# One transformer layer over bracket depths with a top-2 expert mixture

A Trainium2 kernel in raw Bass, and a series of changes to it. Each change is traced through the code, then its result is given.

The kernel runs one program per engine inside `nc.Block()`, ordered only by semaphores. Levels are handled eight at a time: `one_block(0)` always runs, and the other blocks run under `If(more > 0)`. The tensor engine writes eight PSUM banks that change role during a block: attention sums, normalised rows, gate logits, expert products and expanded output. Expert products come in sixteen slots of two experts per block; the vector engine's `combine` scales each by its gate, adds it into `acc` and raises `y_read`, which lets the tensor engine reuse the bank. Finished rows are split into three parts, laid out by DMA into `rows`, expanded to tokens through `ps_o`, moved to `stage` and stored.

## The inputs

The reference program's inputs, by name, type and shape:

~~~text
x: int32 [64, 128]
L0_tok_level_emb: float32 [32, 256]
L0_attn_Wq: float32 [256, 256]
L0_attn_Wkv: float32 [512, 256]
L0_attn_Wproj: float32 [256, 256]
L0_attn_bproj: float32 [256]
L0_ffn_gate_w: float32 [8, 256]
L0_ffn_gate_b: float32 [8]
L0_ffn_expert_w: float32 [8, 256, 256]
L0_ffn_expert_b: float32 [8, 256]
~~~

## The kernel

This version passes the check below. Parts that the changes do not touch are left out, as marked.

~~~python
from contextlib import ExitStack
import concourse.bass as bass
from concourse import mybir
F32, F32R, BF16 = mybir.dt.float32, mybir.dt.float32r, mybir.dt.bfloat16
I8, I16, I32 = mybir.dt.int8, mybir.dt.int16, mybir.dt.int32
ALU = mybir.AluOpType
ACT = mybir.ActivationFunctionType
AX = mybir.AxisListType
B, N, C = 64, 128, 256
L, H, D = 32, 16, 16
E, K = 8, 2
SCALE_EMB, EPS = 0.15, 1e-5
OPEN, CLOSE = (40, 91, 123), (41, 93, 125)
QF = 16.0
LB = 8
NBLK = L // LB
NT = 4
G = B // NT
KC = C // 128
H4 = H // 4
PARTS = 3
PAIR = NT // 2
PAIRS = G // 2
YT = E // 2
SLOTS = NT * YT
LAG = 8
def layer_kernel(nc, x, emb, wqT, wkT, wvT, wpT, bproj, gwT, gb, ew, eb, out, lev_dram):
    ctx = ExitStack()
    with ctx:
        def sb(name, shape, dt=F32):
            return ctx.enter_context(nc.sbuf_tensor(name, shape, dt))
        def sem(name):
            return ctx.enter_context(nc.semaphore(name))
# ... lines 34 to 139 left out
        bank = [ctx.enter_context(nc.psum_tensor(f"bank{i}", [128, 512], F32)) for i in range(8)]
# ... lines 141 to 145 left out
        ps_deep = bank[5][0:1, 0:1]
        ps_cntT = bank[6][:, 0:B]
        ps_s = bank[0][:, 0:H * LB].rearrange("p (h l) -> p h l", h=H)
        ps_sum = bank[1][:, 0:B]
        ps_den = [bank[4 + i][:, :].rearrange("p (g l j) -> p g l j", g=NT, l=LB) for i in range(H4)]
        ps_z = [bank[2], bank[3]]
        ps_h = [bank[0], bank[1]]
        ps_xnT = [bank[4 + t][:, 0:C].rearrange("p (k r) -> p k r", k=KC) for t in range(NT)]
        ps_lg = bank[3][:, 0:NT * 2 * E].rearrange("p (t a e) -> p t a e", t=NT, a=2)
        ps_gT = bank[3][0:3 * E, :]
        ps_y = [bank[i] for i in (4, 5, 2)]
        ps_o = [bank[6], bank[7]]
        tok_in, emb_in, bp_in = sem("tok_in"), sem("emb_in"), sem("bp_in")
        w_in = {n: sem(f"w{n}_in") for n in "kqvp"}
        gw_in, gb_in, eb_in = sem("gw_in"), sem("gb_in"), sem("eb_in")
        ew_in = [sem(f"ew_in{n}") for n in range(YT)]
        lev_out, levB_in = sem("lev_out"), sem("levB_in")
        rows_in = [sem(f"rows_in{g}") for g in range(NT)]
        stored = sem("stored")
# ... lines 165 to 188 left out
        hb_high, gwh_ready = sem("hb_high"), sem("gwh_ready")
        z8_ready, xh_ready, exg_ready = sem("z8_ready"), sem("xh_ready"), sem("exg_ready")
        gateT_ready, act_staged, h1_ready = sem("gateT_ready"), sem("act_staged"), sem("h1_ready")
        q8k8_ready, v8_ready = sem("q8k8_ready"), sem("v8_ready")
        centred = sem("centred")
        xqT_ps, qk_ps, v_ps, levT_ps, cnt_ps, deep_ps = (sem(n) for n in (
            "xqT_ps", "qk_ps", "v_ps", "levT_ps", "cnt_ps", "deep_ps"))
        cntT_ps, sum_ps = sem("cntT_ps"), sem("sum_ps")
        s_ps, den_ps, z_ps, h1_ps, xnT_ps = (sem(n) for n in ("s_ps", "den_ps", "z_ps", "h1_ps", "xnT_ps"))
        lg_ps, gT_ps, bias_ps, y_ps, o_ps = (sem(n) for n in ("lg_ps", "gT_ps", "bias_ps", "y_ps", "o_ps"))
        W_ORDER = "kqvp"
        w_dram = {"k": wkT, "q": wqT, "v": wvT, "p": wpT}
        OUT_CHUNK = 4
        def by_act(n):
            g, q = divmod(n, PAIRS)
            return YT * g + q // 2 + LAG < SLOTS or q % 2 == 0
        def act_pairs(n):
            return sum(by_act(m) for m in range(n))
        DVE_FIRST = NT * PAIRS - act_pairs(NT * PAIRS)
        STORES_PER_PASS = B // OUT_CHUNK
        FIRST_ORDER = (0, 2, 1, 3, 4, 5, 6, 7)
        def y_bank(s):
            return (ps_y + ps_o)[s] if s < 5 else ps_y[(s - 5) % 3]
        block = ctx.enter_context(nc.Block())
        @block.sync
        def _(sp):
            sp.dma_start(tok[:, :], x).then_inc(tok_in, 16)
            for w in W_ORDER[0:2]:
                sp.dma_start(w_f[w][:, :, :], w_dram[w]).then_inc(w_in[w], 16)
            sp.dma_start(bp2[:, :], bproj.rearrange("(a c) -> a c", a=1).broadcast_to([64, C])).then_inc(bp_in, 16)
            for w in W_ORDER[2:4]:
                sp.dma_start(w_f[w][:, :, :], w_dram[w]).then_inc(w_in[w], 16)
            sp.dma_start(gw[:, :, :], gwT).then_inc(gw_in, 16)
            sp.dma_start(gbB[:, :], gb.rearrange("(a e) -> a e", a=1).broadcast_to([128, E])).then_inc(gb_in, 16)
            sp.dma_start(ebs[:, :], eb.rearrange("(a e) c -> a e c", a=1).broadcast_to([3, E, C])).then_inc(eb_in, 16)
            for n in range(2):
                sp.dma_start(ews[:, n, :, :], ew[:, n]).then_inc(ew_in[n], 16)
# ... lines 226 to 228 left out
            for g in range(NT):
                sp.dma_start(levB[32 * g:32 * g + 32, :],
                             lev_dram[G * g:G * (g + 1), :].rearrange("(a j) n -> a (j n)", a=1)
                             .broadcast_to([32, G * N])).then_inc(levB_in, 16)
            for n in range(2, YT):
                sp.wait_ge(ewl_ready, KC * (n - 1))
                sp.dma_start(ews[:, n % 2, :, :], ew[:, n]).then_inc(ew_in[n], 16)
            def relayout(blk, g):
                for part, ready in enumerate((row_high, row_mid, row_low)):
                    sp.wait_ge(ready, NT * blk + g + 1)
                    at = 32 * g + LB * part
                    sp.dma_start(rows[at:at + LB, :, :], row3[g % 2][:, part, :]).then_inc(rows_in[g], 16)
            def first_store():
                for i in range(2):
                    sp.wait_ge(act_staged, i + 1)
                    sp.dma_start(out[2 * i:2 * i + 2].rearrange("b n c -> n b c"), stage[:, 2 * i:2 * i + 2, :])\
                        .then_inc(stored, 16)
            def store(g, chunks, staged=True):
                for c in chunks:
                    b0 = G * g + OUT_CHUNK * c
                    if staged:
                        n = PAIRS * g + OUT_CHUNK // 2 * (c + 1)
                        sp.wait_ge(act_staged, act_pairs(n))
                        if n > act_pairs(n):
                            sp.wait_ge(dve_staged, n - act_pairs(n))
                    sp.dma_start(out[b0:b0 + OUT_CHUNK].rearrange("b n c -> n b c"),
                                 stage[:, b0:b0 + OUT_CHUNK, :]).then_inc(stored, 16)
            CHUNKS = G // OUT_CHUNK
# ... lines 257 to 265 left out
            store(NT - 1, range(CHUNKS))
            sp.wait_ge(deep_ready, 1)
            more = sp.value_load(deep[0:1, 0:1], min_val=0, max_val=B)
            with sp.If(more > 0):
# ... lines 270 to 278 left out
        def _(pool):
            p = nc.gpsimd
            p.iota(part_i[:, :], pattern=[[0, 1]], base=0, channel_multiplier=1).then_inc(part_ready, 1)
            p.iota(col[:, :], pattern=[[1, 128]], base=0, channel_multiplier=0,
                   allow_small_or_imprecise_dtypes=True).then_inc(col_ready, 1)
            p.memset(mhalf[:, :], -0.5).then_inc(pool_s, 1)
            p.iota(lev_table[:, :, :, :], pattern=[[0, NT], [1, L], [0, G]], base=0, channel_multiplier=0,
                   allow_small_or_imprecise_dtypes=True).then_inc(table_ready, 1)
            pool.wait_ge(pool_s, 1)
            pool.wait_ge(ve1_ready, 1)
            p.tensor_tensor(rs1[:, :], ve1[:, :], mhalf[0:L, :], ALU.pow).then_inc(rs1_ready, 1)
            pool.wait_ge(rs1_ready, 1)
            pool.wait_ge(bp_in, 16)
            p.tensor_tensor(hb[:, :], h0[:, :], bp2[:, :], ALU.add).then_inc(hb_sum, 1)
            pool.wait_ge(hb_high, 1)
            p.tensor_tensor(hbp[32:64, :], hb[32:64, :], hbp[32:64, :].bitcast(F32), ALU.subtract).then_inc(hb_low, 1)
            pool.wait_ge(hb_low, 1)
            def low_weights(n):
                pool.wait_ge(ewh_ready, n + 1)
                for k in range(KC):
                    p.tensor_tensor(ewl[:, n, k, :], ews[:, n % 2, k, :], ewh[:, n, k, :].bitcast(F32), ALU.subtract)\
                        .then_inc(ewl_ready, 1)
            for n in range(YT - 1):
                low_weights(n)
            def one_block(blk):
                for i in range(PAIR):
                    pool.wait_ge(ve2_ready, PAIR * blk + i + 1)
                    p.tensor_tensor(rs2[:, 2 * i:2 * i + 2], ve2[:, 2 * i:2 * i + 2], mhalf[:, :].broadcast_to([128, 2]),
                                    ALU.pow).then_inc(rs2_ready, 1)
                if isinstance(blk, int):
                    low_weights(YT - 1)
# ... lines 310 to 322 left out
            def quantise(n):
                w = W_ORDER[n]
                act.wait_ge(w_in[w], 16)
                a.activation(w_8[w][:, :, :], w_f[w][:, :, :], ACT.Copy, scale=QF).then_inc(w8_ready, 1)
                act.wait_ge(w8_ready, n + 1)
                a.activation(w_b[w][:, :, :], w_8[w][:, :, :], ACT.Copy, scale=1 / QF).then_inc(wb_ready, 1)
            def high_weights(n):
                act.wait_ge(ew_in[n], 16)
                a.activation(ewh[:, n, :, :], ews[:, n % 2, :, :], ACT.Copy).then_inc(ewh_ready, 1)
# ... lines 332 to 384 left out
                def move(g, pairs):
                    if not first:
                        return
                    for q in pairs:
                        if by_act(PAIRS * g + q):
                            act.wait_ge(o_ps, PAIRS * g + q + 1)
                            b0 = G * g + 2 * q
                            a.activation(stage[:, b0:b0 + 2, :].rearrange("p b c -> p (b c)"), ps_o[q % 2][:, :],
                                         ACT.Copy).then_inc(act_staged, 1)
# ... lines 394 to 406 left out
        def _(dve):
            v = nc.vector
            done = [0, 0]
            def mark(ins, blk=None):
                done[blk is not None] += 1
                ins.then_inc(dve_s, 1)
                return done[1] if blk is not None else done[0]
            def need(n, blk=None):
                dve.wait_ge(dve_s, n if blk is None else done[0] + STEPS * blk + n)
            def flat(c, n):
                return col[:, 0:c].rearrange("p (c a) -> p c a", a=1).broadcast_to([128, c, n])
            v.memset(zeros[:, :], 0.0)
# ... lines 419 to 435 left out
            v.tensor_scalar(is_low[:, :], part_f[0:3 * E, 5:6], 1.0, None, ALU.is_equal)
            v.tensor_scalar(ident[:, :], col[:, :], part_f[:, 0:1], None, ALU.is_equal).then_inc(ident_ready, 1)
            v.tensor_scalar(mask_q[:, :, :], flat(8, LB), part_f[:, 3:4], None, ALU.is_equal)
            v.tensor_scalar(mask_l[:, :, :], flat(LB, B), lev8[:, :], None, ALU.is_equal)
            v.tensor_scalar(sel_h[:, :, :], flat(H, L), part_f[:, 5:6], None, ALU.is_equal)
            dve.wait_ge(emb_in, 16)
            v.tensor_scalar(h0[:, :], emb2[:, :], SCALE_EMB, None, ALU.mult).then_inc(h0_ready, 1)
            dve.wait_ge(tok_in, 16)
            d1 = mark(v.tensor_scalar(delta[:, :], tok[:, :], float(OPEN[0]), float(1 - L), ALU.is_equal, ALU.add))
# ... lines 445 to 452 left out
            need(s2)
            v.tensor_scalar(ve1[:, :], mv1[:, 1:2], EPS, QF ** -2, ALU.add, ALU.mult).then_inc(ve1_ready, 1)
            need(d3)
            need(mark(v.scalar_tensor_tensor(delta[:, :], tok[:, :], float(CLOSE[0]), delta[:, :], ALU.is_equal, ALU.subtract)))
# ... lines 457 to 461 left out
            need(x1)
            v.tensor_scalar(xq[:, :], xq8[:, :], 1 / QF, None, ALU.mult).then_inc(xq_ready, 1)
            need(d6)
            d7 = mark(v.tensor_tensor_scan(scan_out[:, :, :].rearrange("p n t -> p (n t)"),
# ... lines 466 to 468 left out
            v.tensor_copy(xqT4[:, :, :, :], ps_xqT.rearrange("p k (a l) -> p k a l", a=1)
                          .broadcast_to([128, KC, 4, L])).then_inc(xqT_ready, 1)
            need(d7)
            v.tensor_copy(lev[:, :], scan_out[:, :, 1]).then_inc(lev_ready, 1)
# ... lines 473 to 479 left out
            v.tensor_tensor(onehot[:, :, :, :], levT[:, :].rearrange("p (g a j) -> p g a j", g=NT, a=1)
                            .broadcast_to([128, NT, L, G]), lev_table[:, :, :, :], ALU.is_equal).then_inc(onehot_ready, 1)
            def one_block(blk):
                done[1] = 0
                first = isinstance(blk, int)
                def step(ins):
                    return mark(ins, blk)
                def after(n):
                    need(n, blk)
                def values(i):
                    v.scalar_tensor_tensor(v_blk[:, i], flat(4, D), part_f[:, 4:5],
                                           v8[:, 64 * i:64 * i + 64].rearrange("p (b d) -> p b d", b=4),
                                           ALU.is_equal, ALU.mult).then_inc(v_ready, 1)
                if first:
                    dve.wait_ge(q8k8_ready, 1)
                for k in range(KC):
                    v.scalar_tensor_tensor(
                        q_blk[:, k], q8[:, k:k + 1, bass.ds(blk * LB, LB)].broadcast_to([128, 8, LB]),
                        1 / QF, mask_q[:, :, :], ALU.mult, ALU.mult).then_inc(q_blk_ready, 1)
                if first:
                    dve.wait_ge(deep_ps, 1)
                    v.tensor_copy(deep[:, :], ps_deep).then_inc(deep_ready, 1)
                dve.wait_ge(s_ps, blk + 1)
                v.tensor_scalar(s8[:, :, :], ps_s, D ** -0.5 * QF, None, ALU.mult).then_inc(s8_ready, 1)
                if first:
                    dve.wait_ge(cnt_ps, 1)
                    v.tensor_tensor(cnt[:, :, :], ps_cnt.rearrange("p (a j) -> p a j", a=1).broadcast_to([128, NT, G]),
                                    quarter[:, :].rearrange("p (g a) -> p g a", a=1).broadcast_to([128, NT, G]),
                                    ALU.mult).then_inc(cnt_ready, 1)
                    dve.wait_ge(v8_ready, 1)
                    values(0)
                    values(1)
                dve.wait_ge(e_ready, 2 * blk + 2)
                v.tensor_tensor(exl[:, :, :], ex[:, :, :], exh[:, :, :].bitcast(F32), ALU.subtract).then_inc(exl_ready, 1)
                if first:
                    dve.wait_ge(cntT_ps, 1)
                    dve.wait_ge(cnt16_ready, 1)
                    v.tensor_copy(cntT[:, :], ps_cntT).then_inc(cntT_ready, 1)
                    values(2)
                    values(3)
                dve.wait_ge(sum_ps, blk + 1)
                after(step(v.reciprocal(rden[:, :], ps_sum)))
                for part in range(PARTS):
                    n = step(v.tensor_copy(rden3[:, part, :], rden[:, :]))
                    after(n)
                    if part < PARTS - 1:
                        n = step(v.tensor_tensor(rden[:, :], rden[:, :], rden3[:, part, :], ALU.subtract))
                    v.tensor_tensor(rden_x[:, part], rden3[:, part:part + 1, :].broadcast_to([128, LB, B]),
                                    mask_l[:, :, :], ALU.mult).then_inc(rden_ready, 1)
                    if part < PARTS - 1:
                        after(n)
                if not first:
                    v.tensor_scalar(lev8[:, :], lev8[:, :], float(LB), None, ALU.add).then_inc(lev8_ready, 1)
                    v.tensor_scalar(lev32[:, :], lev32[:, :], float(-LB), None, ALU.add).then_inc(lev8_ready, 1)
                    dve.wait_ge(lev8_ready, 2 * blk + 0)
                v.tensor_scalar(sel[:, :, :], flat(LB, G)[0:64], lev32[0:64, :], None, ALU.is_equal).then_inc(sel_ready, 1)
                c = cntT[:, :].rearrange("p (g a j) -> p g a j", g=NT, a=1).broadcast_to([128, NT, LB, G])
                dve.wait_ge(own_ready, 4 * blk + 4)
                def probabilities(i):
                    dve.wait_ge(den_ps, H4 * blk + i + 1)
                    if i >= 2:
                        dve.wait_ge(pc_ready, H4 * blk + i - 1)
                    own = ex_own[:, i, :].rearrange("p (g l j) -> p g l j", g=1, j=1).broadcast_to([128, NT, LB, G])
                    v.tensor_tensor(p16[i % 2][:, :, :, :], ps_den[i], own, ALU.mult).then_inc(p16_ready, 1)
                probabilities(0)
                for i in range(H4):
                    if i + 1 < H4:
                        probabilities(i + 1)
                    dve.wait_ge(p16_ready, H4 * blk + i + 1)
                    v.tensor_tensor(pc[:, i], p16[i % 2][:, :, :, :], c, ALU.mult).then_inc(pc_ready, 1)
                def picks(quarters):
                    for i in quarters:
                        at = slice(i * G * N // 4, (i + 1) * G * N // 4)
                        v.tensor_scalar(pick[:, :, :].rearrange("p j n -> p (j n)")[:, at], levB[:, at], lev8[:, :], None,
                                        ALU.is_equal).then_inc(pick_ready, 1)
                if first:
                    v.tensor_tensor(lower[:, :, :], col[:, 0:E].rearrange("p (a f) -> p a f", a=1)
                                    .broadcast_to([128, E, E]), flat(E, E), ALU.is_lt)
                    dve.wait_ge(eb_in, 16)
                    b1 = step(v.tensor_copy(eb3[:, :], ebs[:, :]))
                    dve.wait_ge(levB_in, 16 * NT)
                picks(range(0, 1))
                for i in range(PAIR):
                    dve.wait_ge(z8_ready, 3 * blk + i + 2)
                    v.tensor_scalar(zq[:, :, 256 * i:256 * i + 256], z8[:, :, 256 * i:256 * i + 256], 1 / QF, None,
                                    ALU.mult).then_inc(zq_ready, 1)
                if first:
                    dve.wait_ge(gwh_ready, 1)
                    v.tensor_tensor(gw2[:, :, 1, :], gw[:, :, :], gw2[:, :, 0, :].bitcast(F32), ALU.subtract).then_inc(gwl_ready, 1)
                def norm_stats(i):
                    dve.wait_ge(h1_ps, PAIR * blk + i + 1)
                    for t in (2 * i, 2 * i + 1):
                        n = step(v.bn_stats(st2[:, t], ps_h[i][:, C * (t % 2):C * (t % 2) + C]))
# ... lines 573 to 582 left out
                def norm(t):
                    if t % 2 == 0:
                        dve.wait_ge(rs2_ready, PAIR * blk + t // 2 + 1)
                    dve.wait_ge(centred, NT * blk + t + 1)
                    v.tensor_scalar(xn2[t], xc[t], rs2[:, t:t + 1], None, ALU.mult).then_inc(xn2_ready, 1)
                norm_stats(0)
                norm_stats(1)
# ... lines 590 to 596 left out
                for t in range(NT):
                    dve.wait_ge(xh_ready, NT * blk + t + 1)
                    v.tensor_tensor(xl[:, t, :, :], ps_xnT[t], xh[:, t, :, :].bitcast(F32), ALU.subtract)\
                        .then_inc(xl_ready, 1)
                if first:
                    after(b2)
                    v.scalar_tensor_tensor(eb3[:, :], ebs[:, :], is_low[:, :], eb3[:, :].bitcast(F32),
                                           ALU.mult, ALU.add).then_inc(eb3_ready, 1)
                if first:
                    dve.wait_ge(gb_in, 16)
                dve.wait_ge(lg_ps, blk + 1)
                after(step(v.tensor_tensor(lg[:, :, :], ps_lg[:, :, 1], gbB[:, :].rearrange("p (a e) -> p a e", a=1)
                                           .broadcast_to([128, NT, E]), ALU.add)))
                after(step(v.tensor_tensor(lg[:, :, :], ps_lg[:, :, 0], lg[:, :, :], ALU.add)))
                f = lg[:, :, :].rearrange("p t (a f) -> p t a f", a=1).broadcast_to([128, NT, E, E])
                e = lg[:, :, :].rearrange("p t (e a) -> p t e a", a=1).broadcast_to([128, NT, E, E])
                tied = step(v.tensor_tensor(eq[:, :, :, :], f, e, ALU.is_equal))
                v.tensor_tensor(gt[:, :, :, :], f, e, ALU.is_gt)
                top = step(v.tensor_reduce(ntop[:, :], lg[:, :, :], axis=AX.X, op=ALU.max, negate=True))
                after(tied)
                tied = step(v.tensor_tensor(eq[:, :, :, :], eq[:, :, :, :], lower[:, :, :].rearrange("p (a e) f -> p a e f", a=1)
                                            .broadcast_to([128, NT, E, E]), ALU.mult))
                after(top)
                v.tensor_tensor(lgm[:, :, :], lg[:, :, :], ntop[:, :].rearrange("p (t a) -> p t a", a=1)
                                .broadcast_to([128, NT, E]), ALU.add).then_inc(top_ready, 1)
                after(tied)
                after(step(v.tensor_tensor(gt[:, :, :, :], gt[:, :, :, :], eq[:, :, :, :], ALU.add)))
                after(step(v.tensor_reduce(rank[:, :, :], gt[:, :, :, :], axis=AX.X, op=ALU.add)))
                dve.wait_ge(exg_ready, blk + 1)
                after(step(v.scalar_tensor_tensor(kept[:, :, :], rank[:, :, :], K - 0.5, exg[:, :, :], ALU.is_lt, ALU.mult)))
                after(step(v.tensor_reduce(gsum[:, :], kept[:, :, :], axis=AX.X, op=ALU.add)))
                after(step(v.reciprocal(grec[:, :], gsum[:, :])))
                over = grec[:, :].rearrange("p (t a) -> p t a", a=1).broadcast_to([128, NT, E])
                v.tensor_tensor(gate[:, :, :], kept[:, :, :], over, ALU.mult)
                v.tensor_tensor(gate3[:, :, 0, :], kept[:, :, :], over, ALU.mult)
                after(step(v.tensor_tensor(gate3[:, :, 1, :], kept[:, :, :], over, ALU.mult)))
                v.tensor_tensor(gate3[:, :, 2, :], gate[:, :, :], gate3[:, :, 0, :].bitcast(F32), ALU.subtract)\
                    .then_inc(gate_ready, 1)
                def combine(t, e):
                    n, odd = divmod(e, 2)
                    s = YT * t + n
                    order = FIRST_ORDER if t == 0 else range(E)
                    if odd == 0:
                        dve.wait_ge(y_ps, SLOTS * blk + s + 1)
                    base = E * (NT * blk + t)
                    at, y, g = acc[t % 2][:, odd, :], y_bank(s)[:, odd * C:(odd + 1) * C], gate[:, t, e:e + 1]
                    if e == 0:
                        if t >= 2:
                            dve.wait_ge(res_ready, NT * blk + t - 1)
                        ins = v.tensor_scalar(at, y, g, None, ALU.mult)
                    elif e == 1:
                        dve.wait_ge(h1_ready, NT * blk + t + 1)
                        ins = v.scalar_tensor_tensor(at, y, g, h1[t], ALU.mult, ALU.add)
                    else:
                        dve.wait_ge(y_read, base + order.index(e - 2) + 1)
                        ins = v.scalar_tensor_tensor(at, y, g, at, ALU.mult, ALU.add)
                    ins.then_inc(y_read, 1)
                def result(t):
                    out3 = row3[t % 2]
                    dve.wait_ge(y_read, E * (NT * blk + t + 1))
                    v.tensor_tensor(res[:, :], acc[t % 2][:, 0, :], acc[t % 2][:, 1, :], ALU.add).then_inc(res_ready, 1)
                    dve.wait_ge(res_ready, NT * blk + t + 1)
                    if t >= 2:
                        dve.wait_ge(rows_in[t - 2], 16 * PARTS * (blk + 1))
                    v.tensor_copy(out3[:, 0, :], res[:, :]).then_inc(row_high, 1)
                    dve.wait_ge(row_high, NT * blk + t + 1)
                    v.tensor_tensor(rest[:, :], res[:, :], out3[:, 0, :], ALU.subtract).then_inc(rest_ready, 1)
                    dve.wait_ge(rest_ready, NT * blk + t + 1)
                    v.tensor_copy(out3[:, 1, :], rest[:, :]).then_inc(row_mid, 1)
                    dve.wait_ge(row_mid, NT * blk + t + 1)
                    v.tensor_tensor(out3[:, 2, :], rest[:, :], out3[:, 1, :], ALU.subtract).then_inc(row_low, 1)
                def move(g, pairs):
                    for q in pairs:
                        if first and by_act(PAIRS * g + q):
                            continue
                        dve.wait_ge(o_ps, PAIRS * (NT * blk + g) + q + 1)
                        b0 = G * g + 2 * q
                        at = stage[:, b0:b0 + 2, :].rearrange("p b c -> p (b c)")
                        if first:
                            v.tensor_copy(at, ps_o[q % 2][:, :]).then_inc(dve_staged, 1)
                        else:
                            v.tensor_tensor(at, at, ps_o[q % 2][:, :], ALU.add).then_inc(dve_staged, 1)
                for s in range(SLOTS + LAG):
                    if s < SLOTS:
                        t, n = divmod(s, YT)
                        order = FIRST_ORDER if t == 0 else range(E)
                        combine(t, order[2 * n])
                        if s == 0:
                            picks(range(1, 4))
                        combine(t, order[2 * n + 1])
                        if n == YT - 1:
                            result(t)
                    if s >= LAG:
                        g, n = divmod(s - LAG, YT)
                        move(g, range(2 * n, 2 * n + 2))
                assert done[1] == STEPS + (2 if first else 0), done
                if first:
                    done[0] += 2
            STEPS = 25
            one_block(0)
            dve.wait_ge(deep_ready, 1)
            more = dve.value_load(deep[0:1, 0:1], min_val=0, max_val=B)
            with dve.If(more > 0):
                dve.wait_ge(stored, 16 * (STORES_PER_PASS + 1))
                with dve.Fori(1, NBLK) as blk:
                    one_block(blk)
                dve.wait_ge(res_ready, NT * NBLK)
            dve.wait_ge(res_ready, NT)
        @block.tensor
        def _(pe):
            mm = nc.tensor.matmul
            WARM = 3
            def warm(n, b=bank[7]):
                for _ in range(n):
                    mm(b[:, :], ident[:, :], warm_up[:, :], start=True, stop=True)
# ... lines 712 to 731 left out
            pe.wait_ge(flag_ready, 1)
            mm(ps_deep, deep_flag[:, :], ones[0:64, :], start=True, stop=True).then_inc(deep_ps, 1)
            def one_block(blk):
                first = isinstance(blk, int)
# ... lines 736 to 750 left out
                if first:
                    warm(1)
                    pe.wait_ge(cnt_ready, 1)
                    mm(ps_cntT, rep[:, :, :].rearrange("p a l -> p (a l)"), cnt[:, :, :].rearrange("p g j -> p (g j)"),
                       start=True, stop=True).then_inc(cntT_ps, 1)
                pe.wait_ge(exl_ready, blk + 1)
                if first:
# ... lines 758 to 763 left out
                if first:
                    pe.wait_ge(cntT_ready, 1)
                    pe.wait_ge(deep_ready, 1)
                for i in range(H4):
                    for part in range(PARTS):
# ... lines 769 to 774 left out
                for i in range(H4):
                    if first and i:
                        warm(1, bank[0])
                    pe.wait_ge(pc_ready, H4 * blk + i + 1)
                    if first:
                        pe.wait_ge(v_ready, i + 1)
                    at = 64 * (i % 2)
                    ins = mm(ps_z[i // 2][at:at + 64, :], v_blk[:, i].rearrange("p a d -> p (a d)"),
# ... lines 783 to 786 left out
                for i in range(PAIR):
                    pe.wait_ge(zq_ready, PAIR * blk + i + 1)
                    if i == 0:
                        pe.wait_ge(sel_ready, blk + 1)
# ... lines 791 to 800 left out
                def transposed(t):
                    pe.wait_ge(xn2_ready, NT * blk + t + 1)
                    for k in range(KC):
                        ins = nc.tensor.transpose(ps_xnT[t][:, k, :], xn2[t][:, k * 128:(k + 1) * 128], identF[:, :])
                    ins.then_inc(xnT_ps, 1)
                def products(o, t, k, high, low, start, stop):
                    mm(o, xh[:, t, k, :], high, start=start, stop=False)
                    mm(o, xh[:, t, k, :], low, start=False, stop=False)
                    return mm(o, xl[:, t, k, :], high, start=False, stop=stop)
                def logits(t):
                    pe.wait_ge(xl_ready, NT * blk + t + 1)
                    if first and t == 0:
                        pe.wait_ge(gwl_ready, 1)
                    for k in range(KC):
                        for x in (xh, xl):
                            ins = mm(ps_lg[:, t].rearrange("p a e -> p (a e)"), x[:, t, k, :],
                                     gw2[:, k].rearrange("p a e -> p (a e)"), start=(k == 0 and x is xh),
                                     stop=(k == KC - 1 and x is xl))
                    if t == NT - 1:
                        ins.then_inc(lg_ps, 1)
                def expert_pair(s, k):
                    t, n = divmod(s, YT)
                    if k == 0 and s >= 5:
                        read = E * NT * blk + 2 * (s - 4 if s < 8 else s - 2)
                        pe.wait_ge(y_read, read + 1 if s == 5 else read)
                    if first and t == 0:
                        pe.wait_ge(ewl_ready, KC * n + k + 1)
                    ins = products(y_bank(s)[:, :], t, k, ewh[:, n, k, :], ewl[:, n, k, :], k == 0, k == KC - 1)
                    if k == KC - 1:
                        ins.then_inc(y_ps, 1)
                GATED = 2
                def expand(g, pairs):
                    for q in pairs:
                        if q == 0:
                            if g == 0:
                                pe.wait_ge(pick_ready, 4 * (blk + 1))
                            pe.wait_ge(rows_in[g], 16 * PARTS * (blk + 1))
                        n = PAIRS * g + q
                        if n < 2:
                            pe.wait_ge(y_read, E * NT * blk + 2 * (n + 4))
                        else:
                            if not first:
                                pe.wait_ge(dve_staged, NT * PAIRS * (blk - 1) + DVE_FIRST + n - 1)
                            elif by_act(n - 2):
                                pe.wait_ge(act_staged, act_pairs(n - 1))
                            else:
                                pe.wait_ge(dve_staged, n - 1 - act_pairs(n - 1))
                        at = 32 * g
                        for half in range(2):
                            j = 2 * q + half
                            ins = mm(ps_o[q % 2][:, half * C:(half + 1) * C],
                                     pick[at:at + PARTS * LB, j, :], rows[at:at + PARTS * LB, j, :],
                                     start=True, stop=True)
                        ins.then_inc(o_ps, 1)
                if first:
                    warm(4)
                for t in range(NT):
                    transposed(t)
                if first:
                    warm(WARM, bank[2])
                for t in range(NT):
                    logits(t)
                for s in range(SLOTS + LAG):
                    if s < SLOTS:
                        expert_pair(s, 0)
                        if s == GATED + 1:
                            if first:
                                pe.wait_ge(eb3_ready, 1)
                            for t in range(NT):
                                pe.wait_ge(gateT_ready, PAIR * blk + t // 2 + 1)
                                ins = mm(ps_h[t // 2][:, C * (t % 2):C * (t % 2) + C], gateT[:, 128 * t:128 * t + 128],
                                         eb3[:, :], start=False, stop=True, skip_group_check=True)
                                if t % 2:
                                    ins.then_inc(bias_ps, 1)
                        expert_pair(s, 1)
                        if s == GATED:
                            pe.wait_ge(gate_ready, blk + 1)
                            for t in range(NT):
                                ins = nc.tensor.transpose(ps_gT[:, 128 * t:128 * t + 128],
                                                          gate3[:, t].rearrange("p a e -> p (a e)").bitcast(F32),
                                                          identF[:, :])
                            ins.then_inc(gT_ps, 1)
                    if s >= LAG:
                        g, n = divmod(s - LAG, YT)
# ... lines 885 to 892 left out
_INS = ["x", "emb", "wqT", "wkT", "wvT", "wpT", "bproj", "gwT", "gb", "ew", "eb"]
def kernel(**inputs):
# ... lines 895 to 897 left out
    def by_channel(w):
        return np.asarray(w).T.reshape(KC, 128, -1).transpose(1, 0, 2)
# ... lines 900 to 916 left out
    args = [nc.dram_tensor(n, a.shape, mybir.dt.from_np(a.dtype), kind="ExternalInput").ap() for n, a in arrays.items()]
    out = nc.dram_tensor("out", (B, N, C), F32, kind="ExternalOutput").ap()
    lev_dram = nc.dram_tensor("lev_dram", (B, N), BF16, kind="Internal").ap()
# ... lines 920 to 923 left out
~~~

## The check

Each version is built for the chip and then run in the instruction-level simulator with its race detector on. The run must end, and the outputs must be finite and agree with the reference within bounds. A version can fail by a data race (a PSUM bank conflict among them), a semaphore race, a deadlock, NaN or inf, wrong values, a read of memory that it has not written, or a refusal by the build. The simulator fills memory that was never written with NaN and refuses most reads of bytes that still belong to an earlier tile.

## Change 1, to the kernel above

~~~diff
--- before.py
+++ after.py
@@ -206,7 +206,11 @@
             return sum(by_act(m) for m in range(n))
         DVE_FIRST = NT * PAIRS - act_pairs(NT * PAIRS)
         STORES_PER_PASS = B // OUT_CHUNK
-        FIRST_ORDER = (0, 2, 1, 3, 4, 5, 6, 7)
+        def order(t):
+            return (0, 2, 4, 1, 3, 5, 6, 7) if t == 0 else range(E)
+        def reads_to(s):
+            t, n = divmod(s, YT)
+            return E * t + 1 + max(order(t).index(e) for e in (2 * n, 2 * n + 1))
         def y_bank(s):
             return (ps_y + ps_o)[s] if s < 5 else ps_y[(s - 5) % 3]
         block = ctx.enter_context(nc.Block())
@@ -635,7 +639,6 @@
                 def combine(t, e):
                     n, odd = divmod(e, 2)
                     s = YT * t + n
-                    order = FIRST_ORDER if t == 0 else range(E)
                     if odd == 0:
                         dve.wait_ge(y_ps, SLOTS * blk + s + 1)
                     base = E * (NT * blk + t)
@@ -648,7 +651,7 @@
                         dve.wait_ge(h1_ready, NT * blk + t + 1)
                         ins = v.scalar_tensor_tensor(at, y, g, h1[t], ALU.mult, ALU.add)
                     else:
-                        dve.wait_ge(y_read, base + order.index(e - 2) + 1)
+                        dve.wait_ge(y_read, base + order(t).index(e - 2) + 1)
                         ins = v.scalar_tensor_tensor(at, y, g, at, ALU.mult, ALU.add)
                     ins.then_inc(y_read, 1)
                 def result(t):
@@ -679,11 +682,10 @@
                 for s in range(SLOTS + LAG):
                     if s < SLOTS:
                         t, n = divmod(s, YT)
-                        order = FIRST_ORDER if t == 0 else range(E)
-                        combine(t, order[2 * n])
-                        if s == 0:
-                            picks(range(1, 4))
-                        combine(t, order[2 * n + 1])
+                        for i in (2 * n, 2 * n + 1):
+                            combine(t, order(t)[i])
+                            if t == 0 and i == 0:
+                                picks(range(1, 4))
                         if n == YT - 1:
                             result(t)
                     if s >= LAG:
@@ -807,22 +809,20 @@
                     mm(o, xh[:, t, k, :], high, start=start, stop=False)
                     mm(o, xh[:, t, k, :], low, start=False, stop=False)
                     return mm(o, xl[:, t, k, :], high, start=False, stop=stop)
-                def logits(t):
-                    pe.wait_ge(xl_ready, NT * blk + t + 1)
-                    if first and t == 0:
-                        pe.wait_ge(gwl_ready, 1)
-                    for k in range(KC):
-                        for x in (xh, xl):
+                def logits(x, ready):
+                    for t in range(NT):
+                        pe.wait_ge(ready, NT * blk + t + 1)
+                        if first and t == 0 and x is xh:
+                            pe.wait_ge(gwl_ready, 1)
+                        for k in range(KC):
                             ins = mm(ps_lg[:, t].rearrange("p a e -> p (a e)"), x[:, t, k, :],
-                                     gw2[:, k].rearrange("p a e -> p (a e)"), start=(k == 0 and x is xh),
-                                     stop=(k == KC - 1 and x is xl))
-                    if t == NT - 1:
-                        ins.then_inc(lg_ps, 1)
+                                     gw2[:, k].rearrange("p a e -> p (a e)"), start=(x is xh and t == 0 and k == 0),
+                                     stop=(x is xl and k == KC - 1), skip_group_check=True)
+                    return ins
                 def expert_pair(s, k):
                     t, n = divmod(s, YT)
                     if k == 0 and s >= 5:
-                        read = E * NT * blk + 2 * (s - 4 if s < 8 else s - 2)
-                        pe.wait_ge(y_read, read + 1 if s == 5 else read)
+                        pe.wait_ge(y_read, E * NT * blk + reads_to(s - 5 if s < 8 else s - 3))
                     if first and t == 0:
                         pe.wait_ge(ewl_ready, KC * n + k + 1)
                     ins = products(y_bank(s)[:, :], t, k, ewh[:, n, k, :], ewl[:, n, k, :], k == 0, k == KC - 1)
@@ -856,10 +856,8 @@
                     warm(4)
                 for t in range(NT):
                     transposed(t)
-                if first:
-                    warm(WARM, bank[2])
-                for t in range(NT):
-                    logits(t)
+                logits(xh, xh_ready)
+                logits(xl, xl_ready).then_inc(lg_ps, 1)
                 for s in range(SLOTS + LAG):
                     if s < SLOTS:
                         expert_pair(s, 0)
~~~

The change moves expert 4 ahead of expert 1 in the first tile's `combine` order, derives `expert_pair`'s waits from `reads_to`, and runs `logits` as an `xh` pass then an `xl` pass with one `start`. Two things are to be checked: whether every `ps_lg` column overwrites on its first product and accumulates afterwards, and whether each `y_read` wait covers both reads of the bank being reused.

`ps_lg` is 64 columns of `bank[3]`, sixteen per tile, on 128 partitions. `start` is true once, for `x is xh and t == 0 and k == 0`. The Trainium skill's PSUM page states that this clears the written bits of the whole bank in every quadrant written. That product overwrites columns 0 to 15, and the first product of tiles 1 to 3 meets clear bits and overwrites too. The other three products per column meet set bits and add. The `ps_gT` transposes, also in `bank[3]`, come later on the same queue, behind `gate_ready`.

In `order(0)` experts 0 to 5 stand at positions 0, 3, 1, 4, 2 and 5, so `reads_to` gives 4, 5 and 6 for slots 0 to 2. Slots 5 to 7 reuse those banks, 4, 5 and 2, and wait for exactly these counts. From slot 8 the bank was slot `s - 3`'s; slot 8 waits for 12, both reads of slot 5.

Expert 4 needs `y_ps` at 3, which the tensor engine reaches before its `gate_ready` wait. No circle forms and every bank is free when rewritten.

Verdict: it passes the check.

Result: the version passed the check.

## Change 2, on top of change 1

~~~diff
--- before.py
+++ after.py
@@ -822,7 +822,8 @@
                 def expert_pair(s, k):
                     t, n = divmod(s, YT)
                     if k == 0 and s >= 5:
-                        pe.wait_ge(y_read, E * NT * blk + reads_to(s - 5 if s < 8 else s - 3))
+                        read = E * NT * blk + 2 * (s - 4 if s < 8 else s - 2)
+                        pe.wait_ge(y_read, read + 1 if s == 5 else read)
                     if first and t == 0:
                         pe.wait_ge(ewl_ready, KC * n + k + 1)
                     ins = products(y_bank(s)[:, :], t, k, ewh[:, n, k, :], ewl[:, n, k, :], k == 0, k == KC - 1)
@@ -837,7 +838,7 @@
                             pe.wait_ge(rows_in[g], 16 * PARTS * (blk + 1))
                         n = PAIRS * g + q
                         if n < 2:
-                            pe.wait_ge(y_read, E * NT * blk + 2 * (n + 4))
+                            pe.wait_ge(y_read, E * NT * blk + reads_to(n + 3))
                         else:
                             if not first:
                                 pe.wait_ge(dve_staged, NT * PAIRS * (blk - 1) + DVE_FIRST + n - 1)
~~~

The change replaces the `reads_to` count in `expert_pair` with closed-form `y_read` counts and makes `expand` use `reads_to(n + 3)` for its first two pairs. Two things are to be checked: whether the counts for slots 5 to 7 cover both reads of the bank's previous slot under `order(0)`, and whether `reads_to(3)` and `reads_to(4)` cover the last reads of the `ps_o` banks.

`y_bank(5)` is `ps_y[0]`, bank 4, last filled by slot 0 with experts 0 and 1 of tile 0. `order(0)` is `(0, 2, 4, 1, 3, 5, 6, 7)`, and each `combine` raises `y_read` once, so expert 1's read of bank 4 is the fourth. For slot 5 the new line gives `2 * (5 - 4) + 1`, which is 3. The count reaches 3 when expert 4 has been read. The tensor engine may then write slot 5 into bank 4 while `combine(0, 1)` still waits for `h1_ready` or is reading columns 256 to 511. The vector side has waited for `y_ps` no further than 3, so it is not ordered against slot 5 either.

Slot 6 holds a second fault: it waits for 4, but expert 3's read of bank 5 is the fifth. Slot 5 comes first on the tensor queue. Slot 7 waits for 6, which suffices.

In `expand`, `reads_to(3)` is 8 and `reads_to(4)` is 10, the last reads of banks 6 and 7, so that place holds. The write and the read of bank 4 are unordered.

Verdict: it fails with a data race.

Result: the version failed with a data race.

~~~text
PsumBankConflict: PSUM bank conflict (core 0): DVE READ(bank4) and the earlier PE WRITE(bank4) both use PSUM bank 4, partitions 0-31, and nothing orders them: the earlier instruction is PE instruction #143 and engine DVE is only synchronized with PE instructions through #126. Two engines may not access one 2048-byte PSUM bank within the same 32-partition quadrant at the same time, reads included and whether or not their bytes overlap (here partitions 0-127 on PE and 0-127 on DVE): the bank is one single-ported RAM per partition and the hardware does not arbitrate. On trn2 the NEFF runs to completion and NRT reports TRAINIUM_NC_ERROR_TYPE_PSUM_COLLISION (NRT_EXEC_COMPLETED_WITH_ERR, code 1004), a colliding read can return corrupted data and a colliding Activation or DVE write is mostly dropped; measured for every pairing of a PE write, an Activation read or write and a DVE read or write in one block, clean across quadrants and across banks. Order the two with a semaphore wait, or put them on different banks. (neuron-cc's scheduler fences such pairs, in a pass concourse does not run; Tile serializes the accesses to each PSUM bank.)
[cut]
~~~

## Change 3, on top of change 1

~~~diff
--- before.py
+++ after.py
@@ -195,7 +195,7 @@
             "xqT_ps", "qk_ps", "v_ps", "levT_ps", "cnt_ps", "deep_ps"))
         cntT_ps, sum_ps = sem("cntT_ps"), sem("sum_ps")
         s_ps, den_ps, z_ps, h1_ps, xnT_ps = (sem(n) for n in ("s_ps", "den_ps", "z_ps", "h1_ps", "xnT_ps"))
-        lg_ps, gT_ps, bias_ps, y_ps, o_ps = (sem(n) for n in ("lg_ps", "gT_ps", "bias_ps", "y_ps", "o_ps"))
+        lgl_ps, lg_ps, gT_ps, bias_ps, y_ps, o_ps = (sem(n) for n in ("lgl_ps", "lg_ps", "gT_ps", "bias_ps", "y_ps", "o_ps"))
         W_ORDER = "kqvp"
         w_dram = {"k": wkT, "q": wqT, "v": wvT, "p": wpT}
         OUT_CHUNK = 4
@@ -208,6 +208,9 @@
         STORES_PER_PASS = B // OUT_CHUNK
         def order(t):
             return (0, 2, 4, 1, 3, 5, 6, 7) if t == 0 else range(E)
+        def sum_of(t, e):
+            i = order(t).index(e)
+            return 0 if i == 1 and t == 0 else i % 2
         def reads_to(s):
             t, n = divmod(s, YT)
             return E * t + 1 + max(order(t).index(e) for e in (2 * n, 2 * n + 1))
@@ -608,9 +611,10 @@
                                            ALU.mult, ALU.add).then_inc(eb3_ready, 1)
                 if first:
                     dve.wait_ge(gb_in, 16)
-                dve.wait_ge(lg_ps, blk + 1)
+                dve.wait_ge(lgl_ps, blk + 1)
                 after(step(v.tensor_tensor(lg[:, :, :], ps_lg[:, :, 1], gbB[:, :].rearrange("p (a e) -> p a e", a=1)
                                            .broadcast_to([128, NT, E]), ALU.add)))
+                dve.wait_ge(lg_ps, blk + 1)
                 after(step(v.tensor_tensor(lg[:, :, :], ps_lg[:, :, 0], lg[:, :, :], ALU.add)))
                 f = lg[:, :, :].rearrange("p t (a f) -> p t a f", a=1).broadcast_to([128, NT, E, E])
                 e = lg[:, :, :].rearrange("p t (e a) -> p t e a", a=1).broadcast_to([128, NT, E, E])
@@ -632,8 +636,9 @@
                 after(step(v.reciprocal(grec[:, :], gsum[:, :])))
                 over = grec[:, :].rearrange("p (t a) -> p t a", a=1).broadcast_to([128, NT, E])
                 v.tensor_tensor(gate[:, :, :], kept[:, :, :], over, ALU.mult)
-                v.tensor_tensor(gate3[:, :, 0, :], kept[:, :, :], over, ALU.mult)
-                after(step(v.tensor_tensor(gate3[:, :, 1, :], kept[:, :, :], over, ALU.mult)))
+                high = step(v.tensor_tensor(gate3[:, :, 0, :], kept[:, :, :], over, ALU.mult))
+                v.tensor_tensor(gate3[:, :, 1, :], kept[:, :, :], over, ALU.mult)
+                after(high)
                 v.tensor_tensor(gate3[:, :, 2, :], gate[:, :, :], gate3[:, :, 0, :].bitcast(F32), ALU.subtract)\
                     .then_inc(gate_ready, 1)
                 def combine(t, e):
@@ -642,7 +647,7 @@
                     if odd == 0:
                         dve.wait_ge(y_ps, SLOTS * blk + s + 1)
                     base = E * (NT * blk + t)
-                    at, y, g = acc[t % 2][:, odd, :], y_bank(s)[:, odd * C:(odd + 1) * C], gate[:, t, e:e + 1]
+                    at, y, g = acc[t % 2][:, sum_of(t, e), :], y_bank(s)[:, odd * C:(odd + 1) * C], gate[:, t, e:e + 1]
                     if e == 0:
                         if t >= 2:
                             dve.wait_ge(res_ready, NT * blk + t - 1)
@@ -651,7 +656,8 @@
                         dve.wait_ge(h1_ready, NT * blk + t + 1)
                         ins = v.scalar_tensor_tensor(at, y, g, h1[t], ALU.mult, ALU.add)
                     else:
-                        dve.wait_ge(y_read, base + order(t).index(e - 2) + 1)
+                        before = [f for f in order(t)[:order(t).index(e)] if sum_of(t, f) == sum_of(t, e)]
+                        dve.wait_ge(y_read, base + order(t).index(before[-1]) + 1)
                         ins = v.scalar_tensor_tensor(at, y, g, at, ALU.mult, ALU.add)
                     ins.then_inc(y_read, 1)
                 def result(t):
@@ -809,14 +815,14 @@
                     mm(o, xh[:, t, k, :], high, start=start, stop=False)
                     mm(o, xh[:, t, k, :], low, start=False, stop=False)
                     return mm(o, xl[:, t, k, :], high, start=False, stop=stop)
-                def logits(x, ready):
+                def logits(x, ready, cols):
                     for t in range(NT):
                         pe.wait_ge(ready, NT * blk + t + 1)
                         if first and t == 0 and x is xh:
                             pe.wait_ge(gwl_ready, 1)
                         for k in range(KC):
-                            ins = mm(ps_lg[:, t].rearrange("p a e -> p (a e)"), x[:, t, k, :],
-                                     gw2[:, k].rearrange("p a e -> p (a e)"), start=(x is xh and t == 0 and k == 0),
+                            ins = mm(ps_lg[:, t].rearrange("p a e -> p (a e)")[:, 0:cols], x[:, t, k, :],
+                                     gw2[:, k].rearrange("p a e -> p (a e)")[:, 0:cols], start=(x is xh and t == 0 and k == 0),
                                      stop=(x is xl and k == KC - 1), skip_group_check=True)
                     return ins
                 def expert_pair(s, k):
@@ -837,7 +843,7 @@
                             pe.wait_ge(rows_in[g], 16 * PARTS * (blk + 1))
                         n = PAIRS * g + q
                         if n < 2:
-                            pe.wait_ge(y_read, E * NT * blk + 2 * (n + 4))
+                            pe.wait_ge(y_read, E * NT * blk + reads_to(n + 3))
                         else:
                             if not first:
                                 pe.wait_ge(dve_staged, NT * PAIRS * (blk - 1) + DVE_FIRST + n - 1)
@@ -856,8 +862,8 @@
                     warm(4)
                 for t in range(NT):
                     transposed(t)
-                logits(xh, xh_ready)
-                logits(xl, xl_ready).then_inc(lg_ps, 1)
+                logits(xh, xh_ready, 2 * E).then_inc(lgl_ps, 1)
+                logits(xl, xl_ready, E).then_inc(lg_ps, 1)
                 for s in range(SLOTS + LAG):
                     if s < SLOTS:
                         expert_pair(s, 0)
~~~

The change signals the `xh` logits through `lgl_ps`, narrows the `xl` pass to `E` columns, assigns the `acc` sums through `sum_of`, and adjusts waits around `gate3` and `expand`. Two things are to be checked: whether the vector read of `ps_lg[:, :, 1]` is safe beside the `xl` matmuls into `bank[3]`, and whether each `combine` waits for the previous write of its sum.

Both `logits` passes write `ps_lg`, which lies in `bank[3]` on 128 partitions. The last `xh` matmul raises `lgl_ps`, and the tensor queue goes straight on to eight `xl` matmuls, into columns 0 to 7 of each tile's sixteen. Their only wait is on `xl_ready`, whose four increments the vector engine makes ahead of `dve.wait_ge(lgl_ps, blk + 1)`. That wait releases the vector read of `ps_lg[:, :, 1]`, columns 8 to 15, with nothing holding back the `xl` matmuls; `dve.wait_ge(lg_ps, blk + 1)` stands after the read. The Trainium skill's PSUM page makes bank and quadrant the unit of collision, so disjoint columns do not separate the two engines.

For tile 0, `sum_of` puts experts 0, 2, 4, 3, 6 in sum 0 and 1, 5, 7 in sum 1. Experts 2, 4, 3 and 6 wait for counts 1, 2, 3 and 5, and experts 5 and 7 for 4 and 6, each the count of the previous write to that sum. In later tiles `e` waits for `e - 2`. The sums hold; the read of `bank[3]` is unordered against the `xl` writes.

Verdict: it fails with a data race.

Result: the version failed with a data race.

~~~text
PsumBankConflict: PSUM bank conflict (core 0): DVE READ(bank3) and the earlier PE WRITE(bank3) both use PSUM bank 3, partitions 0-31, and nothing orders them: the earlier instruction is PE instruction #99 and engine DVE is only synchronized with PE instructions through #91. Two engines may not access one 2048-byte PSUM bank within the same 32-partition quadrant at the same time, reads included and whether or not their bytes overlap (here partitions 0-127 on PE and 0-127 on DVE): the bank is one single-ported RAM per partition and the hardware does not arbitrate. On trn2 the NEFF runs to completion and NRT reports TRAINIUM_NC_ERROR_TYPE_PSUM_COLLISION (NRT_EXEC_COMPLETED_WITH_ERR, code 1004), a colliding read can return corrupted data and a colliding Activation or DVE write is mostly dropped; measured for every pairing of a PE write, an Activation read or write and a DVE read or write in one block, clean across quadrants and across banks. Order the two with a semaphore wait, or put them on different banks. (neuron-cc's scheduler fences such pairs, in a pass concourse does not run; Tile serializes the accesses to each PSUM bank.)
[cut]
~~~
